# A change to a kernel

A Trainium2 kernel in raw Bass. Each change is traced through the code before it is run; then its result is given, and at the end why.

## The inputs

From the reference program:

~~~python
kernel_name = 'mk_prb_d1_jaxref_r4_b0a03f'
~~~

The reference program's inputs, by name, type and shape:

~~~text
L0_attn_x: float32 [1, 4096, 256]
L0_attn_Wq: float32 [256, 256]
L0_attn_Wk: float32 [256, 256]
L0_attn_Wv: float32 [256, 256]
L0_ffn_gate_w: float32 [8, 256]
L0_ffn_gate_b: float32 [8]
L0_ffn_w1: float32 [8, 256, 352]
L0_ffn_b1: float32 [8, 352]
L0_ffn_w3: float32 [8, 256, 352]
L0_ffn_b3: float32 [8, 352]
L0_ffn_w2: float32 [8, 352, 256]
L0_ffn_b2: float32 [8, 256]
L0_ffn_sw1: float32 [256, 352]
L0_ffn_sb1: float32 [352]
L0_ffn_sw3: float32 [256, 352]
L0_ffn_sb3: float32 [352]
L0_ffn_sw2: float32 [352, 256]
L0_ffn_sb2: float32 [256]
~~~

## The kernel

This version passes the check below. Parts that the changes do not touch are left out, as marked.

~~~python
import concourse.bass as bass
from concourse import mybir
from contextlib import ExitStack
T = 4096
D = 256
H = 16
HD = D // H
E = 8
NS = E + 1
F = 352
P = 128
EPS = 1e-5
NT = T // P
QC = 512
CH = 256
NCH = T // QC
TPC = QC // P
TPU = CH // P
DT = D // P
NJ = 2 * DT
NP_ = 2
SROW = 3 * HD
ROWS = SROW + NP_
SHIFT = 2 * HD
HALF = P // 2
ENERGY_SCALE = 1.0 / 16.0
BOUND_LIMIT = 40.0 * 16.0
SB = 3
NPB = 8
SETTLE = 10
QCH = 4
KB = 4
KTB = NT // KB
GS = 2 * NT
GH = 2 * GS
SWEEPS = 2 * H
VC = HD + 1
VW = 32
FT = [128, 128, 96]
VE = D + E
HEAD0_K = 8 * 16
HEAD_K = 4 * 16
HEAD_Q = 16 * 16
TOP = 2
ST = (TOP * T + E * (CH - 1)) // CH
SH = T // CH
UNITS = SH + ST
SA = 8
SZ = SA + ST
FIRST_VALUES = 12
FIRST_GROUPS = 2 * FIRST_VALUES + 3
UNIT_VALUES = 18
UNIT_GROUPS = 2 * UNIT_VALUES
TANH_AT = 39
JOINS = 5
SCATTERS = 3
LATE_LOADS = {0: 2, 1: 3, 3: 4, 6: 5, 11: 6, 16: 7}
BL = 32
NB_ = QC // BL
ROW_LOADS = 4
W13 = 2 * DT * F
W2C = 3 * D
GB = 3
GATHER_FROM = FIRST_GROUPS + SZ * UNIT_GROUPS + 24
GATHER_STEP = 3
X_LOADS = (0, 4, 8, 16, 24, NT)
WARM = 20
FIRST = NCH // 2
XRING = 4
PAIRS = NT // 2
SIDE_PAIR = 5
LATE_PAIR = 10
INNER = PAIRS - 2
LN_GROUPS = ((0, 4), (4, 8), (8, 12), (12, 16), (16, 24), (24, NT))
LN_LOAD = (0, 1, 2, 2, 3, 4)
def shared(u):
    return u < SA or SZ <= u < UNITS
def routed(u):
    return SA <= u < SZ
def width(u):
    return min(CH, BL * (SZ - u)) if routed(u) else CH
def part_of_tokens(u):
    return u if u < SA else u - ST
def unit_start(u):
    return FIRST_GROUPS + u * UNIT_GROUPS
def shared_loads(u):
    return sum(1 for v in range(u + 1) if shared(v) and v % 2 == u % 2)
def key_job(c):
    return 4 * c if c < FIRST else 4 * FIRST + DT * (c - FIRST)
def query_job(c):
    return 4 * c + DT if c < FIRST else 4 * FIRST + DT * c
def pair_bank(n):
    if n >= INNER:
        return 6
    if n < LATE_PAIR:
        return 0 if n < SIDE_PAIR else 4
    return 2 * ((n - LATE_PAIR) % 3)
def late_bank(m):
    return 2 + m % 3
def score_buffer(turn, g):
    return (turn * GH + g) % SB
def prob_slot(g):
    return g % NPB
def layer_program(nc, x, wqT, wkT, wvT, gT, gate_b, w1, w3, w2, b13, b2, ident, hones, prefix, ones, steps_c, out):
# ... lines 105 to 109 left out
    ALU = mybir.AluOpType
    ACT = mybir.ActivationFunctionType
    AX = mybir.AxisListType.X
    ds = bass.ds
    ctx = ExitStack()
    with ctx:
        def sb(name, shape, dt):
            return ctx.enter_context(nc.sbuf_tensor(name, shape, dt))
        def sem(name):
            return ctx.enter_context(nc.semaphore(name))
        qk_parts = nc.dram_tensor("qk_parts", (NP_, 2 * D, T), f32, kind="Internal").ap()
        qshift_parts = nc.dram_tensor("qshift_parts", (NP_, H, T), f32, kind="Internal").ap()
        xnT_rows = nc.dram_tensor("xnT_rows", (D, T), f32, kind="Internal").ap()
        slot_x = nc.dram_tensor("slot_x", (ST * CH, D), f32, kind="Internal").ap()
        slot_y = nc.dram_tensor("slot_y", (ST * CH, D), f32, kind="Internal").ap()
# ... lines 125 to 158 left out
        with ExitStack() as fallback:
            q_every = fallback.enter_context(nc.sbuf_tensor("q_every", [P, T], f32r))
            q_tile = fallback.enter_context(nc.sbuf_tensor("q_tile", [P, P], f32r))
        with ExitStack() as front:
            first_cols = front.enter_context(nc.sbuf_tensor("first_cols", [P, 3072], f32))
            wqk_lo = front.enter_context(nc.sbuf_tensor("wqk_lo", [P, 2, DT, D], f32r))
            wqk_hi = front.enter_context(nc.sbuf_tensor("wqk_hi", [P, 2, DT, D], f32r))
            wvg_lo = front.enter_context(nc.sbuf_tensor("wvg_lo", [P, DT, VE], f32r))
            wvg_hi = front.enter_context(nc.sbuf_tensor("wvg_hi", [P, DT, VE], f32r))
# ... lines 168 to 171 left out
        with ExitStack() as stage:
            x_parts = stage.enter_context(nc.sbuf_tensor("x_parts", [P, XRING * 2 * DT * QC], f32r))
            part_a = stage.enter_context(nc.sbuf_tensor("part_a", [P, 2 * NP_ * DT * QC], f32))
            x_full = stage.enter_context(nc.sbuf_tensor("x_full", [P, 2 * DT * QC], f32))
            part_q = stage.enter_context(nc.sbuf_tensor("part_q", [P, NP_ * DT * QC], f32))
# ... lines 177 to 216 left out
        PS = ctx.enter_context(nc.psum_tensor("PS", [P, 8 * QC], f32))
        def bank(b, n=1):
            return PS[:, b * QC:(b + n) * QC]
# ... lines 220 to 335 left out
        N_CONST = 4
        N_CONST2 = 6
        def stored(c):
            return (c // 2 + 1) * (16 * NP_)
        F_BANK = 6
        O_BANK = 7
        def f_half(w):
            return PS[:, F_BANK * QC + w * CH:F_BANK * QC + (w + 1) * CH]
        q_cols = qk_parts.rearrange("s p (w c i r n) -> s p w c i r n", w=2, c=QCH, i=2, r=2)
        shift_cols = qshift_parts.rearrange("s h (w c i r n) -> s h w c i r n", w=2, c=QCH, i=2, r=2)
        def load_q_rows(queue, h, sweep, landed):
            for r in range(2):
                for i in range(2):
                    dst = q_ring[r * HALF:r * HALF + ROWS, sweep, i * QC:(i + 1) * QC].bitcast(f32)
                    for s in range(2):
                        queue.dma_start(dst[s * HD:(s + 1) * HD], q_cols[s, ds(h * HD, HD), sweep, :, i, r, :]).then_inc(landed, 16)
                    queue.dma_start(dst[SHIFT + NP_:ROWS], q_cols[0, ds(h * HD, HD), sweep, :, i, r, :]).then_inc(landed, 16)
        def load_q_shift(queue, h, sweep, landed):
            for r in range(2):
                for i in range(2):
                    dst = q_ring[r * HALF + SHIFT:r * HALF + SHIFT + NP_, sweep, i * QC:(i + 1) * QC].bitcast(f32)
                    queue.dma_start(dst, shift_cols[:, ds(h, 1), sweep, :, i, r, :].rearrange("s h c n -> (s h) c n")).then_inc(landed, 16)
        def store_shift(queue, half):
            rows = slice(half * HALF, (half + 1) * HALF)
            cols = slice(half * T // 2, (half + 1) * T // 2)
            for s in range(NP_):
                queue.wait_ge(s_s1, NP_ * half + s + 1)
                queue.dma_start(qshift_parts[s, :, cols].rearrange("h (c t) -> c h t", c=FIRST), spart[rows, s, :].bitcast(f32)).then_inc(s_sst[half], 16)
        block = ctx.enter_context(nc.Block())
        @block.sync
        def _(sp):
            def load_x(i):
                lo, hi = X_LOADS[i], X_LOADS[i + 1]
                sp.dma_start(resid[:, lo:hi, :], x_v[:, lo:hi, :]).then_inc(s_x[i], 16)
# ... lines 370 to 384 left out
            def load_k_chunk(n):
                for r in range(2):
                    dst = k_stack[r * HALF:r * HALF + ROWS, n * QC:(n + 1) * QC].bitcast(f32)
                    sp.dma_start(dst[0:SHIFT],
                                 qk_parts[0, D:D + HD, n * QC:(n + 1) * QC].unsqueeze(0).to_broadcast([2, HD, QC])).then_inc(s_k[n // 2], 16)
                    sp.dma_start(dst[SHIFT + NP_:ROWS], qk_parts[1, D:D + HD, n * QC:(n + 1) * QC]).then_inc(s_k[n // 2], 16)
            def load_k_rows(h, i):
                cols = slice(i * KTB * P, (i + 1) * KTB * P)
                for r in range(2):
                    dst = k_stack[r * HALF:r * HALF + ROWS, cols].bitcast(f32)
                    sp.dma_start(dst[0:SHIFT],
                                 qk_parts[0, ds(D + h * HD, HD), cols].unsqueeze(0).to_broadcast([2, HD, KTB * P])).then_inc(s_k[i], 16)
                    sp.dma_start(dst[SHIFT + NP_:ROWS], qk_parts[1, ds(D + h * HD, HD), cols]).then_inc(s_k[i], 16)
            x_rows = xnT_rows.rearrange("(t p) n -> p t n", p=P)
            def store_keys(c):
                for s, ready in enumerate((s_hi, s_res)):
                    sp.wait_ge(ready, key_job(c) + DT)
                    sp.dma_start(store_v[s][:, DT:2 * DT, c * QC:(c + 1) * QC], key_part[c % 2][:, s, :, :].bitcast(f32)).then_inc(s_kst[c % 2], 16)
            def store_queries(c):
                for s, ready in enumerate((s_hi, s_res)):
                    sp.wait_ge(ready, query_job(c) + DT)
                    landed = s_qst[c % 2] if c < FIRST else s_qlate[c - FIRST]
                    sp.dma_start(store_v[s][:, 0:DT, c * QC:(c + 1) * QC], query_part[c][:, s, :, :].bitcast(f32)).then_inc(landed, 16)
# ... lines 408 to 454 left out
            def expert_of(u):
                if shared(u):
                    return 0
                if u == SA:
                    sp.wait_ge(s_pos, 2)
                return sp.value_load(tile_slot[0:1, u - SA:u - SA + 1], min_val=1, max_val=E)
            def load_up(u):
                sp.wait_ge(s_w13, u)
                if u >= 2:
                    sp.wait_ge(s_prod, 3 * (u - 1))
                slot = expert_of(u)
                sp.dma_start(w13_raw[:, 0, :, :], w1[ds(slot, 1), :, :].rearrange("e (t p) n -> p (e t) n", p=P)).then_inc(s_w13r, 16)
                sp.dma_start(w13_raw[:, 1, :, :], w3[ds(slot, 1), :, :].rearrange("e (t p) n -> p (e t) n", p=P)).then_inc(s_w13r, 16)
                sp.dma_start(bias_sb[:, u % 2, :], b13[ds(slot, 1), :, :].rearrange("e p n -> (e p) n")).then_inc(s_b[u % 2], 16)
            def load_down(u):
                if u == 0:
                    sp.wait_ge(s_wz, 1)
                else:
                    sp.wait_ge(s_w2, u)
                slot = expert_of(u)
                sp.dma_start(w2_raw[:, 0:2, :], w2[ds(slot, 1), 0:2 * P, :].rearrange("e (t p) n -> p (e t) n", p=P)).then_inc(s_w2r, 16)
                sp.dma_start(w2_raw[0:FT[2], 2, :], w2[ds(slot, 1), 2 * P:F, :].rearrange("e p n -> (e p) n")).then_inc(s_w2r, 16)
                sp.dma_start(w2_raw[FT[2]:FT[2] + 1, 2, :], b2[ds(slot, 1), :]).then_inc(s_w2r, 16)
            def load_slots(u):
                sp.wait_ge(s_xboth, u - 1)
                if u == SA:
                    for half in range(2):
                        sp.wait_ge(s_scat[half], 16 * TPU * TOP * SH // 2)
                rows = slot_x[(u - SA) * CH:(u - SA + 1) * CH, :].rearrange("(b r) (t g c) -> g r t b c", r=BL, t=DT, c=BL)
                for g in range(P // BL):
                    dst = slot_in[g * BL:(g + 1) * BL, u % 2, :].rearrange("p (t b c) -> p t b c", t=DT, c=BL)
                    sp.dma_start(dst, rows[g]).then_inc(s_slots[u % 2], 16)
            def next_queries(h, sweep):
                sp.wait_ge(s_scores, h * GH + (sweep + 1) * GS + sweep * SETTLE)
                load_q_rows(sp, h + 1, sweep, s_q[sweep])
                load_q_shift(sp, h + 1, sweep, s_q[sweep])
            def next_keys(h, i):
                sp.wait_ge(s_scores, h * GH + GS + 2 * KTB * (i + 1) + (SETTLE if i == KB - 1 else 0))
                load_k_rows(h + 1, i)
            def zero_rows(lo, hi):
                for i in range(lo, hi):
                    sp.wait_ge(s_scores, 10 + i)
                    sp.dma_start(slot_x[i * CH:(i + 1) * CH, :].rearrange("(p a) d -> p (a d)", p=P), zeros[:, :]).then_inc(s_zst, 16)
            loaded = [0]
            def head_loads(limit):
                while loaded[0] < 6 * (H - 1):
                    h, n = loaded[0] // 6, loaded[0] % 6
                    if h * GH + GS + (0, 16, 32, 48, 64 + SETTLE, 64 + SETTLE)[n] >= limit:
                        return
                    if n == 0:
                        next_queries(h, 0)
                    elif n < 5:
                        next_keys(h, n - 1)
                    else:
                        next_queries(h, 1)
                    loaded[0] += 1
# ... lines 511 to 527 left out
            head_loads(H * GH)
            sp.wait_ge(s_resid, SH + SWEEPS - 2)
            for c in range(QCH):
                sp.wait_ge(s_used, (c + 1) * TPC)
                sp.dma_start(out_v[:, c * TPC:(c + 1) * TPC, :], resid[:, c * TPC:(c + 1) * TPC, :]).then_inc(s_out, 16)
            for c in range(QCH, NCH):
                sp.wait_ge(s_used, (c + 1) * TPC)
                sp.wait_ge(s_yc, SZ + 2 * (c - QCH) + 2)
                sp.dma_start(out_v[:, c * TPC:(c + 1) * TPC, 0:D - HD], resid[:, c * TPC:(c + 1) * TPC, 0:D - HD]).then_inc(s_out, 16)
            sp.wait_ge(s_resid, SH + SWEEPS)
            for c in range(QCH, NCH - 2):
                sp.dma_start(out_v[:, c * TPC:(c + 1) * TPC, D - HD:D], resid[:, c * TPC:(c + 1) * TPC, D - HD:D]).then_inc(s_out, 16)
            sp.wait_ge(s_out, 16 * (NCH + QCH))
        @block.tensor
        def _(pe):
# ... lines 543 to 549 left out
            def turn_first():
                for t in range(TPC):
                    pe.wait_ge(s_first, t + 1)
                    for dt in range(DT):
                        last = pe.transpose(bank(dt)[:, t * P:(t + 1) * P], xn[:, 0, t, dt * P:(dt + 1) * P], ident_sb[:, :])
                last.then_inc(s_tr, 1)
                turned[0] += 1
            def turn_xn(c):
                pe.wait_ge(s_xn, c)
                if c:
                    pe.wait_ge(s_xt, DT * c)
                    pe.wait_ge(s_xh, DT * c)
                if paired[0]:
                    pe.wait_ge(s_vc, min(paired[0], SIDE_PAIR))
                for dt in range(DT):
                    for t in range(TPC):
                        last = pe.transpose(bank(dt)[:, t * P:(t + 1) * P], xn[:, c % 2, t, dt * P:(dt + 1) * P], ident_sb[:, :])
                last.then_inc(s_tr, 1)
                turned[0] += 1
            def first_project(w, i):
                for dt in range(DT):
                    pe.wait_ge(s_xt, dt + 1)
                    cols = xfull[:, 0, dt, :]
                    if w == 0:
                        cols = cols.rearrange("p (t j r) -> p j t r", t=TPC, j=QCH)
                    last = pe.matmul(bank(4 - 2 * w + i), wqk[:, w, dt, i * P:(i + 1) * P], cols, start=(dt == 0), stop=(dt == DT - 1))
                last.then_inc(s_qk, 1)
            def project(c, w, i, b):
                cols = slice(i * P, (i + 1) * P)
                def moving(buf, dt):
                    return buf[:, dt, :] if w else buf[:, dt, :].rearrange("p (t j r) -> p j t r", t=TPC, j=QCH)
# ... lines 581 to 589 left out
            def keys(c, i):
                if c == 1 and i == 0:
                    pe.wait_ge(s_wl, 1)
                pe.wait_ge(s_res, key_job(c - 1) + i + 1)
                project(c, 1, i, 2 + i)
            def queries(c, i):
                pe.wait_ge(s_res, query_job(c - 1) + i + 1)
                project(c, 0, i, 4 + i)
            def late_queries(c, i):
                m = (c - FIRST) * DT + i
                pe.wait_ge(s_res, key_job(NCH - 1) + m + 1 if m < DT else query_job(FIRST) + m - 2)
                if m == 2:
                    pe.wait_ge(s_vc, LATE_PAIR)
                project(c, 0, i, late_bank(m))
            def key_norms(c):
                pe.wait_ge(s_sq, key_job(c) + DT)
                own = slice(P - H - H * c, 2 * P - H - H * c)
                for dt in range(DT):
                    last = pe.matmul(bank(7), hones_b[:, dt, own], sq[:, 1, dt, :],
                                     start=(c == 0 and dt == 0), stop=(c == NCH - 1 and dt == DT - 1))
                last.then_inc(s_nk, 1)
            def query_norms(c):
                pe.wait_ge(s_sq, query_job(c) + DT)
                own = slice(P - H - H * c, 2 * P - H - H * c)
                for dt in range(DT):
                    last = pe.matmul(bank(6 if c < FIRST else 5), hones_b[:, dt, own], sq[:, 0, dt, :],
                                     start=(c % FIRST == 0 and dt == 0), stop=(c % FIRST == FIRST - 1 and dt == DT - 1))
                last.then_inc(s_nq, 1)
# ... lines 618 to 667 left out
                    query_norms(FIRST - 1)
                if c < NCH - 1:
                    turn_xn(c + 1)
                if c == FIRST:
                    value_rows(5)
                keys(c, 1)
                value_rows(c + 2)
                key_norms(c)
            late_queries(4, 0)
            late_queries(4, 1)
            pe.wait_ge(s_mk, 1)
            pe.transpose(bank(7)[0:1, 0:P], kmax[:, 0:1], ident_sb[:, :]).then_inc(s_kt, 1)
            late_queries(5, 0)
            query_norms(4)
            late_queries(5, 1)
            pe.wait_ge(s_krow, 1)
            pe.matmul(bank(7)[:, P:P + 1], krow[0:1, 0:P], ones_sb[0:1, 0:1], start=True, stop=True).then_inc(s_kb, 1)
            late_queries(6, 0)
            query_norms(5)
            late_queries(6, 1)
            late_queries(7, 0)
            query_norms(6)
            late_queries(7, 1)
            value_rows(10)
            query_norms(7)
            value_rows(11)
            pe.wait_ge(s_gcol, 1)
            pe.transpose(bank(6)[0:1, 0:P], qbound[:, 1:2], ident_sb[:, :]).then_inc(s_grow, 1)
            for n in range(12, INNER):
                value_rows(n)
            pe.wait_ge(s_kone, 2)
            pe.wait_ge(s_flag, 1)
            flag = pe.value_load(flag_i[0:1, 0:1], min_val=0, max_val=1)
            with pe.If(flag):
                pe.wait_ge(s_vc, INNER)
                pe.wait_ge(s_qzero, 1)
                with pe.Fori(0, H) as h:
                    pe.wait_ge(s_gload, h * 64 + 64)
                    pe.sem_inc(s_pass, 1)
                    with pe.Fori(0, NT) as t:
                        pe.wait_ge(s_gq, h * NT + t + 1)
                        for half in range(2):
                            for n in range(4):
                                col = (4 * half + n) * QC
                                last = pe.matmul(bank(4 * half + n), q_tile[0:ROWS, :], k_stack[0:ROWS, col:col + QC],
                                                 start=True, stop=True)
                            last.then_inc(s_gs, 1)
                        pe.wait_ge(s_gr, h * (2 * NT) + (t * 2 + 2))
                        pe.sem_inc(s_pass, 1)
                pe.wait_ge(s_loop, H * NT)
                for t in range(NT):
                    last = pe.transpose(PS[0:H, t * P:(t + 1) * P], nmax[:, t, :], ident_sb[:, :])
                last.then_inc(s_gt, 1)
                pe.wait_ge(s_shift, NCH)
                pe.wait_ge(s_again, 4 * 16)
            def scores(h, turn, g):
                sweep, i = g // GS, g % 2
                kt = g % GS // 2
                if g % GS == 0:
                    if h == 0 and sweep == 0:
                        pe.wait_ge(s_qfirst, HEAD_Q)
                    else:
                        pe.wait_ge(s_q[sweep], (h + sweep) * HEAD_Q)
                if sweep == 0 and kt % KTB == 0 and i == 0:
                    pe.wait_ge(s_k[kt // KTB], h * HEAD_K + HEAD0_K)
                for r in range(2):
                    rows = slice(r * HALF, r * HALF + ROWS)
                    last = pe.matmul(bank(2 * score_buffer(turn, g) + r), k_stack[rows, kt * P:(kt + 1) * P],
                                     q_ring[rows, sweep, i * QC:(i + 1) * QC], start=True, stop=True)
                last.then_inc(s_scores, 1)
            def values(h, sweep, kt):
                n = h * 2 + sweep
                if kt == 0 and n:
                    pe.wait_ge(s_osb, n)
                if sweep == 0 and kt % KTB == 0:
                    pe.wait_ge(s_vh, h * KB + (kt // KTB + 1))
                for j in range(QCH):
                    slot = prob_slot(sweep * GS + 2 * kt + j // 2)
                    last = pe.matmul(bank(O_BANK)[VW * j:VW * (j + 1), :], v_head[:, kt, :],
                                     probs[:, slot, (j % 2) * QC:(j % 2 + 1) * QC], start=(kt == 0), stop=(kt == NT - 1))
                if kt == NT - 1:
                    last.then_inc(s_pv, 1)
                elif sweep == 1 and kt % KTB == KTB - 1:
                    last.then_inc(s_pvb, 1)
            def up(u, j, w):
                n = 0
                for dt in range(DT):
                    for a, b in ((w13_hi, x_hi), (w13_hi, x_lo), (w13_lo, x_hi)):
                        last = pe.matmul(f_half(w)[0:FT[j], 0:width(u)], a[u % 2][:, w, dt, j * P:j * P + FT[j]],
                                         b[:, dt * CH:dt * CH + width(u)], start=(n == 0), stop=(n == 3 * DT - 1))
                        n += 1
                return last
            def down(u, t):
                n = 0
                own = min(P, width(u) - t * P)
                for j in range(3):
                    rows = FT[j] + (j == 2)
                    for a, b in ((hid_hi, w2_hi), (hid_hi, w2_lo), (hid_lo, w2_hi)):
                        last = pe.matmul(f_half(t)[0:own, :], a[0:rows, j, t * P:t * P + own], b[0:rows, j, :], start=(n == 0), stop=(n == 8))
                        n += 1
                if (t + 1) * P >= width(u):
                    last.then_inc(s_y, 1)
            def up_both(u, j):
                if u >= UNITS:
                    return
                if j == 2 and u == 0:
                    pe.wait_ge(s_prc, 1)
                if j == 0 and u > 0:
                    pe.wait_ge(s_prod, 3 * u)
                if j == 0:
                    pe.wait_ge(s_w13, u + 1)
                    pe.wait_ge(s_xboth, u + 1)
                if j == 1 or (j == 2 and u == 0):
                    pe.wait_ge(s_prod, 3 * u + j)
                if j == 2 and u > 0:
                    pe.wait_ge(s_yc, u)
                up(u, j, 0)
                up(u, j, 1).then_inc(s_ab, 1)
            def down_tile(u, t):
                if u < 0 or t * P >= width(u):
                    return
                if t == 0:
                    if u + 1 < UNITS:
                        pe.wait_ge(s_prod, 3 * u + 5)
                    pe.wait_ge(s_w2, u + 1)
                    pe.wait_ge(s_hlo, u + 1)
                down(u, t)
            issued = [0, 0, 0]
            def next_scores(count):
                for n in range(issued[0], issued[0] + count):
                    if n < SB:
                        pe.wait_ge(s_vc, INNER)
                    if n >= SB:
                        pe.wait_ge(s_exp, n - SB + 1)
                        issued[2] = max(issued[2], n - SB + 1)
                    if n < H * GH:
                        scores(n // GH, n // GH, n % GH)
                issued[0] += count
            def next_values(count):
                for m in range(issued[1], issued[1] + count):
                    if issued[2] < 2 * m + 2:
                        pe.wait_ge(s_exp, 2 * m + 2)
                        issued[2] = 2 * m + 2
                    values(m // GS, m // NT % 2, m % NT)
                issued[1] += count
            def count_choices():
                pe.wait_ge(s_prod, 2)
                pe.wait_ge(s_mask, 1)
                cm = chosen[:, :, :].rearrange("p t e -> p (t e)")
                pe.matmul(bank(F_BANK)[:, 0:NT * E], prefix_sb[:, :], cm, start=True, stop=True)
                pe.matmul(bank(F_BANK)[:, NT * E:2 * NT * E], ones_sb[:, :], cm, start=True, stop=True).then_inc(s_pre, 1)
            def unit(u):
                next_scores(2)
                up_both(u, 0)
                next_scores(2)
                next_values(2)
                next_scores(3)
                up_both(u, 1)
                next_scores(2)
                next_values(2)
                next_scores(3)
                next_values(2)
                next_scores(3)
                next_values(2)
                next_scores(3)
                if u == 0:
                    count_choices()
                down_tile(u - 1, 0)
                down_tile(u - 1, 1)
                next_scores(3)
                next_values(2)
                next_scores(3)
                next_values(2)
                next_scores(3)
                next_values(2)
                next_scores(2)
                up_both(u, 2)
                next_scores(3)
                next_values(2)
                next_scores(3)
                next_values(2)
                next_scores(1)
            next_scores(SB)
            value_rows(INNER)
            next_scores(2)
            value_rows(INNER + 1)
            next_scores(2)
            pe.wait_ge(s_vin, 2)
            next_values(1)
            for n in range(2):
                next_scores(1)
                next_values(1)
            while issued[1] < FIRST_VALUES:
                next_scores(2)
                next_values(1)
            for u in range(UNITS):
                unit(u)
            for n in range(6):
                next_scores(2)
                next_values(1)
            next_scores(2)
            down_tile(UNITS - 1, 0)
            down_tile(UNITS - 1, 1)
            next_values(1)
            while issued[1] < SWEEPS * NT:
                next_scores(2)
                next_values(1)
        @block.scalar
        def _(act):
            def root(g):
                lo, hi = LN_GROUPS[g]
                act.wait_ge(s_var, g + 1)
                nc.scalar.activation(ln_t[:, 1, lo:hi], ln_t[:, 0, lo:hi], ACT.Sqrt).then_inc(s_std, 1)
            def take_tokens(c):
                act.wait_ge(s_tr, c + 1)
                if c >= 2:
                    act.wait_ge(s_xd[c % 2], 16 * (c // 2))
                    act.wait_ge(s_xl, c - 1)
                for dt in range(DT):
                    nc.scalar.activation(xh[c % XRING][:, dt, :], bank(dt), ACT.Copy).then_inc(s_xh, 1)
                    nc.scalar.activation(xfull[:, c % 2, dt, :], bank(dt), ACT.Copy).then_inc(s_xt, 1)
            def take_first():
                act.wait_ge(s_tr, 1)
                for dt in range(DT):
                    nc.scalar.activation(xfull[:, 0, dt, :], bank(dt), ACT.Copy).then_inc(s_xt, 1)
                for dt in range(DT):
                    nc.scalar.activation(xh[0][:, dt, :], bank(dt), ACT.Copy).then_inc(s_xh, 1)
            def split_keys(c, i):
                if i == 0 and c >= 2:
                    act.wait_ge(s_kst[c % 2], stored(c - 2))
                if i == 0 and c:
                    act.wait_ge(s_nk, c)
                b = 2 + i
                act.wait_ge(s_qk, key_job(c) + i + 1)
                nc.scalar.activation(key_part[c % 2][:, 0, i, :], bank(b), ACT.Copy).then_inc(s_hi, 1)
                nc.scalar.activation(sq[:, 1, i, :], bank(b), ACT.Square).then_inc(s_sq, 1)
            def split_queries(c, i):
                if i == 0 and 2 <= c < 6:
                    act.wait_ge(s_qst[c % 2], stored(c - 2))
                if i == 0 and c == 6:
                    act.wait_ge(s_kst[1], stored(7))
                if i == 0 and c == 7:
                    act.wait_ge(s_kst[0], stored(6))
                if i == 0 and c:
                    act.wait_ge(s_nq, c)
                b = 4 + i if c < FIRST else late_bank((c - FIRST) * DT + i)
                act.wait_ge(s_qk, query_job(c) + i + 1)
                nc.scalar.activation(query_part[c][:, 0, i, :], bank(b), ACT.Copy).then_inc(s_hi, 1)
                nc.scalar.activation(sq[:, 0, i, :], bank(b), ACT.Square).then_inc(s_sq, 1)
            def keep_values(n):
                if n == 12:
                    act.wait_ge(s_qlate[0], 16 * NP_)
                act.wait_ge(s_v, n + 1)
                src = bank(pair_bank(n), 2).rearrange("p (i n) -> p i n", i=2)
                nc.scalar.activation(v_all[:, 2 * n:2 * n + 2, :], src[:, :, 0:VE], ACT.Copy).then_inc(s_vc, 1)
            root(0)
            take_first()
            root(1)
            act.wait_ge(s_const, 16 * N_CONST)
            nc.scalar.activation(wqk_hi[:, :, :, :], wqk, ACT.Copy).then_inc(s_wh, 1)
            split_keys(0, 0)
            split_keys(0, 1)
            take_tokens(1)
            split_queries(0, 0)
            split_queries(0, 1)
            root(2)
            act.wait_ge(s_const2, 16 * N_CONST2)
            nc.scalar.activation(wvg_hi[:, :, :], wvg, ACT.Copy).then_inc(s_vwh, 1)
            for c in range(1, FIRST):
                split_keys(c, 0)
                if c == 3:
                    root(4)
                split_keys(c, 1)
                if c > 1:
                    keep_values(2 * c - 3)
                split_queries(c, 0)
                take_tokens(c + 1)
                split_queries(c, 1)
                if c == 1:
                    root(3)
                keep_values(2 * c - 2)
            for c in range(FIRST, NCH):
                split_keys(c, 0)
                if c < NCH - 1:
                    take_tokens(c + 1)
                if c == FIRST:
                    keep_values(5)
                split_keys(c, 1)
                if c == FIRST:
                    root(5)
                    act.wait_ge(s_nq, FIRST)
                    nc.scalar.activation(qnorm[0:HALF, :], bank(6)[0:HALF, :], ACT.Sqrt).then_inc(s_qn, 1)
                keep_values(c + 2)
            split_queries(4, 0)
            split_queries(4, 1)
            split_queries(5, 0)
            split_queries(5, 1)
            act.wait_ge(s_kb, 1)
            nc.scalar.activation(kmax[:, 1:2], bank(7)[:, P:P + 1], ACT.Sqrt).then_inc(s_kroot, 1)
            split_queries(6, 0)
            split_queries(6, 1)
            split_queries(7, 0)
            split_queries(7, 1)
            keep_values(10)
            act.wait_ge(s_nq, NCH)
            nc.scalar.activation(qnorm[HALF:P, :], bank(5)[HALF:P, :], ACT.Sqrt).then_inc(s_qn, 1)
            nc.scalar.activation(rec[0:1, 0:1], ident_sb[0:1, 0:1], ACT.Exp)
            for n in range(11, INNER):
                keep_values(n)
            def tanh(u):
                act.wait_ge(s_prod, 3 * u + 3)
                if u:
                    act.wait_ge(s_hlo, u)
                nc.scalar.activation(hid[:, :, 0:width(u)], prod[u % 2][:, :, 0:width(u)], ACT.Tanh).then_inc(s_tanh, 1)
            for h in range(H):
                for g in range(GH):
                    if h == 0 and g == 5:
                        act.wait_ge(s_v, PAIRS)
                    if h == 0 and g == 6:
                        for half in range(2):
                            act.wait_ge(s_sst[half], 16 * NP_)
                    if h == 0 and g == 8:
                        act.wait_ge(s_lg_m, 1)
                        nc.scalar.activation(sc, bi, ACT.Exp).then_inc(s_lg_e, 1)
                    act.wait_ge(s_scores, h * GH + (g + 1))
                    nc.scalar.activation(probs[:, prob_slot(g), :], bank(2 * score_buffer(h, g), 2), ACT.Exp,
                                         scale=ENERGY_SCALE).then_inc(s_exp, 1)
                    u, place = divmod(h * GH + g - FIRST_GROUPS - TANH_AT, UNIT_GROUPS)
                    if place == 0 and 0 <= u < UNITS:
                        tanh(u)
            act.wait_ge(s_resid, SH + SWEEPS)
            for c in range(NCH - 2, NCH):
                nc.scalar.dma_start(out_v[:, c * TPC:(c + 1) * TPC, D - HD:D], resid[:, c * TPC:(c + 1) * TPC, D - HD:D]).then_inc(s_out, 16)
        @block.gpsimd
        def _(pool):
            nc.gpsimd.memset(hones_b[:, :, :], 0.0).then_inc(s_hb, 1)
            pool.wait_ge(s_xn, NCH - 1)
            nc.gpsimd.memset(v_head[:, :, :], 0.0).then_inc(s_ones, 1)
            pool.wait_ge(s_ones, 1)
            for r in range(2):
                nc.gpsimd.memset(k_stack[r * HALF + SHIFT:r * HALF + SHIFT + NP_, :].bitcast(f32), 1.0).then_inc(s_kone, 1)
                pool.wait_ge(s_kone, r + 1)
            nc.gpsimd.memset(v_head[:, :, HD:HD + 1], 1.0).then_inc(s_ones, 1)
            pool.wait_ge(s_ones, 2)
            for half in range(2):
                pool.wait_ge(s_qst[half], stored(FIRST - 2 + half))
            load_q_rows(nc.gpsimd, 0, 0, s_qfirst)
            store_shift(nc.gpsimd, 0)
            pool.wait_ge(s_sst[0], 16 * NP_)
            load_q_shift(nc.gpsimd, 0, 0, s_qfirst)
            pool.wait_ge(s_qlate[1], 16 * NP_)
            nc.gpsimd.memset(w2_raw[FT[2]:P, 2, :], 0.0).then_inc(s_wz, 1)
            pool.wait_ge(s_wz, 1)
            nc.gpsimd.memset(zeros[:, :], 0.0).then_inc(s_zero, 1)
            pool.wait_ge(s_zero, 1)
            def load_shared(u):
                if u >= 2:
                    pool.wait_ge(s_xboth, u - 1)
                nc.gpsimd.dma_start(slot_in[:, u % 2, :].rearrange("p (t n) -> p t n", t=DT),
                                    xnT_rows[:, part_of_tokens(u) * CH:(part_of_tokens(u) + 1) * CH].rearrange("(t p) n -> p t n", p=P)).then_inc(s_xin[u % 2], 16)
            def row_load(u):
                if u >= 2:
                    pool.wait_ge(s_scat[u % 2], 16 * TPU * TOP * (u // 2))
                rows = y_sb[:, u % 2, :].rearrange("p (t d) -> p t d", t=TPU)
                nc.gpsimd.dma_start(rows, x[0, u * CH:(u + 1) * CH, :].rearrange("(t p) d -> p t d", p=P)).then_inc(s_xs[u % 2], 16)
            def scatter(u):
                pool.wait_ge(s_scores, unit_start(1 + u // SCATTERS) + 4 + 10 * (u % SCATTERS))
                rows = y_sb[:, u % 2, :].rearrange("p (t d) -> p t d", t=TPU)
                pool.wait_ge(s_xs[u % 2], 16 * (u // 2 + 1))
                for t in range(TPU):
                    tile = u * TPU + t
                    last = nc.gpsimd.tensor_scalar(rows[:, t, :], rows[:, t, :], mv[:, tile, 0:1], rstd[:, tile:tile + 1],
                                                   ALU.subtract, ALU.mult)
                last.then_inc(s_xrow, 1)
                pool.wait_ge(s_xrow, u + 1)
                for t in range(TPU):
                    for k in range(TOP):
                        nc.gpsimd.indirect_dma_start(
                            out=slot_x, out_offset=bass.IndirectOffsetOnAxis(ap=pos[:, u * TPU + t, k:k + 1], axis=0),
                            in_=rows[:, t, :], in_offset=None).then_inc(s_scat[u % 2], 16)
                        if t == 0 and k == 0 and u + 1 < SH:
                            row_load(u + 1)
            def store_y(u):
                pool.wait_ge(s_yc, u + 1)
                nc.gpsimd.dma_start(slot_y[(u - SA) * CH:(u - SA + 1) * CH, :].rearrange("(t p) d -> p t d", p=P),
                                    y_sb[:, u % 2, :].rearrange("p (t d) -> p t d", t=TPU)).then_inc(s_yst[u % 2], 16)
            for half in range(2):
                pool.wait_ge(s_xd[half], 16 * FIRST)
            load_shared(0)
            load_shared(1)
            for u in range(SZ + 1):
                if u + 2 < SA or u + 2 in (SZ, SZ + 1):
                    load_shared(u + 2)
                if u == 0:
                    pool.wait_ge(s_pos, 1)
                    row_load(0)
                    pool.wait_ge(s_zst, 16 * ST)
                for v in range(SCATTERS * u, min(SCATTERS * (u + 1), SH)):
                    scatter(v)
                if routed(u - 1):
                    store_y(u - 1)
            pool.wait_ge(s_yst[0], 16 * ((ST + 1) // 2))
            pool.wait_ge(s_yst[1], 16 * (ST // 2))
            for c in range(NT):
                b = c % GB
                if c in LATE_LOADS:
# ... lines 1074 to 1082 left out
        def _(dve):
            steps = [0]
            def link(ins):
                steps[0] += 1
                ins.then_inc(s_dve, 1)
                dve.wait_ge(s_dve, steps[0])
            V = nc.vector
            V.memset(o_t[:, :, :], 0.0).then_inc(s_warm, 1)
            def variances(g):
                lo, hi = LN_GROUPS[g]
                dve.wait_ge(s_x[LN_LOAD[g]], 16)
                for t in range(lo, hi):
                    last = V.bn_stats(stats[:, t, :], resid[:, t, :])
                link(last)
                for t in range(lo, hi):
                    last = V.bn_aggr(mv[:, t, :], stats[:, t, :])
                link(last)
                V.tensor_scalar(ln_t[:, 0, lo:hi], mv[:, lo:hi, 1], EPS, None, ALU.add).then_inc(s_var, 1)
            def deviations(g):
                lo, hi = LN_GROUPS[g]
                dve.wait_ge(s_var, g + 1)
                dve.wait_ge(s_std, g + 1)
                link(V.reciprocal(rstd[:, lo:hi], ln_t[:, 1, lo:hi]))
                link(V.tensor_tensor(ln_t[:, 2, lo:hi], rstd[:, lo:hi], rstd[:, lo:hi], ALU.mult))
                link(V.tensor_tensor(ln_t[:, 2, lo:hi], ln_t[:, 2, lo:hi], ln_t[:, 0, lo:hi], ALU.mult))
                link(V.tensor_scalar(ln_t[:, 2, lo:hi], ln_t[:, 2, lo:hi], -0.5, 1.5, ALU.mult, ALU.add))
                link(V.tensor_tensor(rstd[:, lo:hi], rstd[:, lo:hi], ln_t[:, 2, lo:hi], ALU.mult))
            def normalise(c):
                if c >= 2:
                    dve.wait_ge(s_tr, c - 1)
                for t in range(TPC):
                    tile = c * TPC + t
                    last = V.tensor_scalar(xn[:, c % 2, t, :], resid[:, tile, :], mv[:, tile, 0:1], rstd[:, tile:tile + 1],
                                           ALU.subtract, ALU.mult)
                    if c == 0:
                        last.then_inc(s_first, 1)
                if c:
                    last.then_inc(s_xn, 1)
            def tokens_low(c):
                for dt in range(DT):
                    dve.wait_ge(s_xt, DT * c + dt + 1)
                    dve.wait_ge(s_xh, DT * c + dt + 1)
                    last = V.tensor_tensor(xl[c % XRING][:, dt, :], xfull[:, c % 2, dt, :], xh[c % XRING][:, dt, :].bitcast(f32), ALU.subtract)
                last.then_inc(s_xl, 1)
            def key_rest(c, i):
                dve.wait_ge(s_sq, key_job(c) + i + 1)
                buf = key_part[c % 2]
                V.tensor_tensor(buf[:, 1, i, :], bank(2 + i), buf[:, 0, i, :].bitcast(f32), ALU.subtract).then_inc(s_res, 1)
            def query_rest(c, i):
                dve.wait_ge(s_sq, query_job(c) + i + 1)
                buf = query_part[c]
                b = 4 + i if c < FIRST else late_bank((c - FIRST) * DT + i)
                V.tensor_tensor(buf[:, 1, i, :], bank(b), buf[:, 0, i, :].bitcast(f32), ALU.subtract).then_inc(s_res, 1)
# ... lines 1136 to 1197 left out
            def shift_rows(half):
                rows = slice(half * HALF, (half + 1) * HALF)
                dve.wait_ge(s_qn, half + 1)
                V.tensor_scalar(spart[rows, 0, :], qnorm[rows, :], kmax[rows, 2:3], None, ALU.mult).then_inc(s_s1, 1)
                dve.wait_ge(s_s1, NP_ * half + 1)
                V.scalar_tensor_tensor(spart[rows, 1, :], qnorm[rows, :], kmax[rows, 2:3], spart[rows, 0, :].bitcast(f32),
                                       ALU.mult, ALU.subtract).then_inc(s_s1, 1)
# ... lines 1205 to 1248 left out
            def copy_v(h, i):
                tiles = slice(i * KTB, (i + 1) * KTB)
                V.tensor_copy(v_head[:, tiles, 0:HD], v_all[:, tiles, ds(h * HD, HD)]).then_inc(s_vh, 1)
            dve.wait_ge(s_ones, 2)
            def keep_inner(n):
                dve.wait_ge(s_v, n + 1)
                src = bank(pair_bank(n), 2).rearrange("p (i n) -> p i n", i=2)
                V.tensor_copy(v_all[:, 2 * n:2 * n + 2, :], src[:, :, 0:VE]).then_inc(s_vin, 1)
# ... lines 1257 to 1265 left out
            def bc(ap):
                return ap.unsqueeze(2).to_broadcast([P, NT, E])
            def over_tokens(ap):
                return ap.unsqueeze(1).to_broadcast([P, NT, E])
# ... lines 1270 to 1301 left out
                def tiles_above(lo, dst):
                    link(V.tensor_scalar(over, cnt, -float(lo), None, ALU.add))
                    link(V.tensor_tensor(cmp_sz[:, :, :], over.unsqueeze(2).to_broadcast([P, E, E]),
                                         steps_sb[:, E:2 * E].unsqueeze(1).to_broadcast([P, E, E]), ALU.is_gt))
                    link(V.reduce_sum(dst, cmp_sz[:, :, :], axis=AX))
# ... lines 1307 to 1321 left out
            def places():
                start, rest, jump = (sizes[:, i, :] for i in (4, 7, 8))
                link(V.tensor_tensor(at, cum, ranks[:, 1, :, :], ALU.subtract))
                link(V.tensor_tensor(at, at, ranks[:, 0, :, :], ALU.add))
                link(V.tensor_tensor(t1, at, over_tokens(rest), ALU.is_ge))
                link(V.tensor_tensor(t1, t1, over_tokens(jump), ALU.mult))
                link(V.tensor_tensor(at, at, over_tokens(start), ALU.add))
                link(V.tensor_tensor(at, at, t1, ALU.add))
                for k, oh in enumerate((oh1, oh2)):
                    link(V.tensor_tensor(t1, at, oh, ALU.mult))
                    link(V.reduce_sum(posf[:, :, k], t1, axis=AX))
                V.tensor_copy(pos[:, :, :], posf[:, :, :]).then_inc(s_pos, 1)
            def experts_of_tiles():
                end, rank = (sizes[:, i, :] for i in (2, 6))
                tiles = steps_sb[0:1, 2 * E:2 * E + ST].unsqueeze(2).to_broadcast([1, ST, E])
                link(V.tensor_tensor(tile_c[:, :, :], tiles, end[0:1, :].unsqueeze(1).to_broadcast([1, ST, E]), ALU.is_ge))
                link(V.reduce_sum(tile_f[:, :], tile_c[:, :, :], axis=AX))
                link(V.scalar_tensor_tensor(tile_f[:, :], tile_c[:, :, E - 1], -float(E), tile_f[:, :], ALU.mult, ALU.add))
                link(V.tensor_tensor(tile_c[:, :, :], tiles, rank[0:1, :].unsqueeze(1).to_broadcast([1, ST, E]), ALU.is_equal))
                link(V.tensor_tensor(tile_c[:, :, :], tile_c[:, :, :],
                                     steps_sb[0:1, 2 * E:3 * E].unsqueeze(1).to_broadcast([1, ST, E]), ALU.mult))
                link(V.reduce_sum(tile_r[:, :], tile_c[:, :, :], axis=AX))
                link(V.scalar_tensor_tensor(tile_f[:, :], tile_r[:, :], 1.0, tile_f[:, :], ALU.add, ALU.add))
                V.tensor_copy(tile_slot[:, :], tile_f[:, :]).then_inc(s_pos, 1)
            changed = [0]
            def resid_written(ins):
                changed[0] += 1
                ins.then_inc(s_resid, 1)
            def take_output(n):
                dve.wait_ge(s_pv, n + 1)
                V.transpose(o_t[:, :, :].rearrange("p b d -> p (b d)"), bank(O_BANK)).then_inc(s_osb, 1)
            def add_output(n):
                h, sweep = n // 2, n % 2
                dve.wait_ge(s_osb, n + 1)
                V.reciprocal(rec[:, :], o_t[:, :, HD]).then_inc(s_loop_a, 1)
                dve.wait_ge(s_loop_a, n + 1)
                V.tensor_tensor(o_n[:, :, :], o_t[:, :, 0:HD], rec[:, :].unsqueeze(2).to_broadcast([P, NB_, HD]),
                                ALU.mult).then_inc(s_norm, 1)
                dve.wait_ge(s_norm, n + 1)
                dve.wait_ge(s_resid, changed[0])
                dst = resid[:, sweep * NT // 2:(sweep + 1) * NT // 2, h * HD:(h + 1) * HD]
                resid_written(V.tensor_tensor(dst, dst, o_n[:, :, :], ALU.add))
                assert n != SWEEPS - 2 or changed[0] == SH + SWEEPS - 2
            def next_v(h, i):
                if i < KB - 1:
                    dve.wait_ge(s_pvb, h * (KB - 1) + (i + 1))
                else:
                    dve.wait_ge(s_pv, h * 2 + 2)
                copy_v(h + 1, i)
            def gate(u, j):
                if j == 0:
                    dve.wait_ge(s_b[u % 2], (u // 2) * 16 + 16)
                dve.wait_ge(s_ab, 3 * u + j + 1)
                V.tensor_scalar(gate_in[0:FT[j], 0:width(u)], f_half(0)[0:FT[j], 0:width(u)], bias_sb[0:FT[j], u % 2, j:j + 1], 0.5,
                                ALU.add, ALU.mult).then_inc(s_gin, 1)
            def product(u, j):
                dve.wait_ge(s_gin, 3 * u + j + 1)
                V.scalar_tensor_tensor(prod[u % 2][0:FT[j], j, 0:width(u)], f_half(1)[0:FT[j], 0:width(u)], bias_sb[0:FT[j], u % 2, 3 + j:4 + j],
                                       gate_in[0:FT[j], 0:width(u)], ALU.add, ALU.mult).then_inc(s_prod, 1)
            def hidden(u):
                dve.wait_ge(s_tanh, u + 1)
                V.scalar_tensor_tensor(hid[:, :, 0:width(u)], hid[:, :, 0:width(u)], 1.0, prod[u % 2][:, :, 0:width(u)], ALU.add, ALU.mult).then_inc(s_hid, 1)
            def hidden_hi(u):
                dve.wait_ge(s_hid, u + 1)
                own = slice(0, width(u))
                V.tensor_copy(hid_hi[:, 0:2, own], hid[:, 0:2, own])
                V.tensor_copy(hid_hi[0:FT[2], 2, own], hid[0:FT[2], 2, own]).then_inc(s_hhi, 1)
            def hidden_lo(u):
                dve.wait_ge(s_hhi, u + 1)
                own = slice(0, width(u))
                V.tensor_tensor(hid_lo[:, 0:2, own], hid[:, 0:2, own], hid_hi[:, 0:2, own].bitcast(f32), ALU.subtract)
                V.tensor_tensor(hid_lo[0:FT[2], 2, own], hid[0:FT[2], 2, own], hid_hi[0:FT[2], 2, own].bitcast(f32),
                                ALU.subtract).then_inc(s_hlo, 1)
            def up_hi(u):
                dve.wait_ge(s_w13r, 32 * (u + 1))
                V.tensor_copy(w13_hi[u % 2][:, :, :, :], w13_raw[:, :, :, :]).then_inc(s_w13h, 1)
            def up_lo(u):
                dve.wait_ge(s_w13h, u + 1)
                V.tensor_tensor(w13_lo[u % 2][:, :, :, :], w13_raw[:, :, :, :], w13_hi[u % 2][:, :, :, :].bitcast(f32), ALU.subtract).then_inc(s_w13, 1)
            def down_hi(u):
                dve.wait_ge(s_w2r, 48 * (u + 1))
                V.tensor_copy(w2_hi[:, :, :], w2_raw[:, :, :]).then_inc(s_w2h, 1)
            def down_lo(u):
                dve.wait_ge(s_w2h, u + 1)
                V.tensor_tensor(w2_lo[:, :, :], w2_raw[:, :, :], w2_hi[:, :, :].bitcast(f32), ALU.subtract).then_inc(s_w2, 1)
            def turn_tokens(u):
                dve.wait_ge(s_slots[u % 2], 16 * ROW_LOADS * ((u - SA) // 2 + 1))
                V.transpose(x_t[:, :], slot_in[:, u % 2, :]).then_inc(s_tt, 1)
            def tokens_hi(u):
                if shared(u):
                    dve.wait_ge(s_xin[u % 2], 16 * shared_loads(u))
                else:
                    dve.wait_ge(s_tt, u - SA + 1)
                dve.wait_ge(s_ab, 3 * u)
                V.tensor_copy(x_hi[:, :], slot_in[:, u % 2, :] if shared(u) else x_t[:, :]).then_inc(s_xhi, 1)
            def tokens_lo(u):
                dve.wait_ge(s_xhi, u + 1)
                V.tensor_tensor(x_lo[:, :], slot_in[:, u % 2, :] if shared(u) else x_t[:, :], x_hi[:, :].bitcast(f32),
                                ALU.subtract).then_inc(s_xboth, 1)
# ... lines 1421 to 1434 left out
            def combine():
                c = joined[0]
                joined[0] += 1
                b = c % GB
                dve.wait_ge(s_got[b], (c // GB + 1) * (16 * TOP))
                dve.wait_ge(s_resid, changed[0])
                row = resid[:, c, :]
                V.scalar_tensor_tensor(row, got[b][:, 0, :], weight[:, c, 0:1], row, ALU.mult, ALU.add).then_inc(s_sum, 1)
                dve.wait_ge(s_sum, c + 1)
                V.scalar_tensor_tensor(row, got[b][:, 1, :], weight[:, c, 1:2], row, ALU.mult, ALU.add).then_inc(s_used, 1)
                dve.wait_ge(s_used, c + 1)
            def after_values(m):
                n, kt = (m - 1) // NT, (m - 1) % NT + 1
                if kt == 2 and n:
                    if n % 2 == 0:
                        next_v(n // 2 - 1, KB - 1)
                    add_output(n - 1)
                if kt == NT:
                    take_output(n)
                elif n % 2 == 1 and n < SWEEPS - 1 and kt % KTB == 0:
                    next_v(n // 2, kt // KTB - 1)
            def join(u, count):
                for n in range(count if u >= SZ + 2 else 0):
                    if joined[0] < NT:
                        combine()
# ... lines 1460 to 1521 left out
            while joined[0] < NT:
                combine()
            for m in range(FIRST_VALUES + (UNITS + 1) * UNIT_VALUES + 2, SWEEPS * NT + 2, 2):
                after_values(m)
            add_output(SWEEPS - 1)
def kernel(**inputs):
    import numpy as np
# ... lines 1529 to 1532 left out
    def columns(shared, routed):
        b = np.concatenate([shared[None], routed], 0)
        full = np.zeros((NS, 3 * P), b.dtype)
        full[:, :F] = b
        return full.reshape(NS, 3, P).transpose(0, 2, 1)
    def slots(shared, routed):
        return np.concatenate([shared[None], routed], 0)
# ... lines 1540 to 1554 left out
    aps = [nc.dram_tensor("in_" + n, v.shape, mb.dt.from_np(v.dtype), kind="ExternalInput").ap() for n, v in arrays.items()]
    out = nc.dram_tensor("out_0", (1, T, D), mb.dt.float32, kind="ExternalOutput").ap()
# ... lines 1557 to 1560 left out
~~~

## The check

Each version is built for the chip and then run in the instruction-level simulator with its race detector on. The run must end, and the outputs must be finite and agree with the reference within bounds. A version can fail by a data race, a semaphore race, a deadlock, NaN or inf, wrong values, a read of memory that it has not written, or a refusal by the build. The simulator fills memory that was never written with NaN and refuses most reads of bytes that still belong to an earlier tile. The race detector takes semaphore waits and drains, with what follows from them, as order. Queue order serves between TensorE's matmuls and transposes, except in the row-tile case below; on another engine it does not order a compute instruction's write after an earlier compute instruction's read, whatever the distance. It also counts as data races, when nothing orders them, two engines on one PSUM bank and 32-partition quadrant, reads included; two matmuls from different row tiles of one tiling mode into one bank and quadrant; and two Pool instructions in which different Q7 cores both read or both write the same 16 partitions, the cores being counted from each operand's start partition. A wait on an engine's compute instruction covers its earlier compute instructions. Most reads of SBUF or PSUM bytes last written under another tensor's name are refused, padding included.

## Change 1, to the kernel above

~~~diff
--- before.py
+++ after.py
@@ -865,12 +865,13 @@
             for n in range(6):
                 next_scores(2)
                 next_values(1)
-            next_scores(2)
+            next_scores(3)
             down_tile(UNITS - 1, 0)
             down_tile(UNITS - 1, 1)
+            next_scores(1)
             next_values(1)
             while issued[1] < SWEEPS * NT:
-                next_scores(2)
+                next_scores(min(2, SWEEPS * GS + SB - issued[0]))
                 next_values(1)
         @block.scalar
         def _(act):
~~~

### Trace

1. The diff has one file and three small edits in the tail of the tensor block, after the last `unit(u)`.
   - `next_scores(2)` becomes `next_scores(3)` ahead of `down_tile(UNITS - 1, 0)`. It touches score banks 0–5, `s_exp` waits and `s_scores` increments.
   - A `next_scores(1)` is added between the last `down_tile` and `next_values(1)`, with the same banks and semaphores.
   - The drain loop asks for `min(2, SWEEPS * GS + SB - issued[0])` groups instead of 2.

2. Starting counts. ST = (8192 + 2040)//256 = 39, SH = 16, UNITS = 55. Ahead of the units `issued` is 27 groups and 12 values. One unit issues 2+2+3+2+3+3+3+3+3+3+2+3+3+1 = 36 groups and 18 values. After 55 units the counts are 2007 and 1002; after `for n in range(6)` they are 2019 and 1008. The old tail went to 2021, then 15 trips to 2051 and 1024. Groups 2048–2050 are waits only, because `if n < H * GH` skips the matmuls.

3. Does the new tail issue every group and value? The 3+1 groups give 2023, and one value gives 1009. SWEEPS*GS + SB = 2048 + 3 = 2051. Trip 0: min(2, 28) = 2, to 2025. Trip 7: from 2037, min(2, 14) = 2. Trip 13: from 2049, min(2, 2) = 2, to 2051. Trip 14: min(2, 0) = 0, then the last value, m = 1023. All 2048 groups and 1024 values are issued, and the total of 2051 is unchanged.

4. Are the score buffers free in time? `score_buffer` gives n % 3, and `pe.wait_ge(s_exp, n - SB + 1)` precedes each group. Group 2021 waits for 2019, meaning the Exp of group 2018 has finished reading that buffer. Group 2022 waits for 2020. Each wait belongs to its own n, so running further ahead of the values does not weaken it.

5. Could Exp overwrite a `probs` slot that `values` still reads? Slot is n % 8, and no direct wait on values precedes the Exp; the cover is `act.wait_ge(s_scores, h * GH + (g + 1))`, which carries the tensor instructions issued earlier. Group n therefore needs values (n-8)//2 issued before it.
   - Group 2021 needs 1006; 0–1007 are issued.
   - Group 2022 needs 1007, which is issued.
   - Trip k issues 2023+2k and 2024+2k. The second needs 1008+k, and exactly 0 to 1008+k have been issued. At k = 0, group 2024 needs 1008, which was issued just before the loop.
   - The last real group, 2047 (k = 12), needs 1019; 1020 is issued.
   The margin falls to nothing but is never negative. The TensorE page says matmuls start and complete in program order, so the increment on the group's last matmul covers those values.

6. Do the values still find their probabilities? Value 1008 needs `s_exp` at 2018; group 2022 has already waited for 2020, so skipping the wait through `issued[2]` is right. Value 1023 needs 2048. Group 2050 waits for exactly that on trip 13, so trip 14 needs no wait even with zero groups.

7. Can the earlier groups form a cycle with the final `down_tile`? It waits for `s_w2` at 55 and `s_hlo` at 55. tanh(54) is placed after group 27 + 39 + 54*36 = 2010, before the Exps in question, and none of those Exps waits for the down product. Value 1007 still precedes the down matmuls, so `s_pv` and `s_pvb` progress seen by the vector queue there is as before. The vector lines left out around the last units cannot be read, but the values' order against `down_tile` has not moved.

8. Do the moved groups outrun operands? Groups 2021 and 2022 are h = 15, g = 101 and 102, sweep 1. Its query wait was at g = 64, and no key reload follows for h = 15. The last reload, `next_queries(14, 1)`, waits for group 1930, already past.

9. Do banks collide? Scores use 0–5 (row tiles r = 0 and 1 in separate banks), `down` uses bank 6 and `values` bank 7. The added neighbours share no bank.

10. Weighing: no fault was found. The riskiest access is the Exp of group 2024 writing slot 0, last read by value 1008; `next_values(1)` before the loop and the `s_scores` wait close it. A pass is forecast.

Verdict before the run: it passes the check (chance of passing: 95 in 100).

### Result

The version passed the check.

## Why change 1 passed

A near version deadlocked:

~~~text
DeadlockException: Deadlock detected!
simulate(): machine quiescent with 8 timeline(s) still parked — deadlock:
  The program has branches, so an instruction said to be still to come may never run.
  Core 0: PE is stuck at I-18141 (EventSemaphore, just before kernel.py:746): s_exp (Sem165) is 2048 and must be >= 2049. Everything found on this core that adds to it has run; ACT I-22638 (Activation, kernel.py:994) is the last in program order.
  Core 0: DVE is stuck at I-26735 (StreamTranspose, kernel.py:1353): s_pv (Sem167) is 31 and must be >= 32. PE I-18145 (Matmult, kernel.py:746) would add 1, but comes 4 instructions after I-18141, where PE is stuck.
[cut]
~~~

From that version to this one:

~~~diff
--- before.py
+++ after.py
@@ -872,5 +872,5 @@
             next_values(1)
             while issued[1] < SWEEPS * NT:
-                next_scores(2)
+                next_scores(min(2, SWEEPS * GS + SB - issued[0]))
                 next_values(1)
         @block.scalar
~~~

The easiest place to break is the count of score groups in the drain loop. Before the tail, `issued` stands at 2019 groups and 1008 values. The 3 + 1 groups and one value make 2023 and 1009, so 15 trips remain for 1024 values. At two groups a trip they would reach 2053.

The code's rule decides: group n first runs `pe.wait_ge(s_exp, n - SB + 1)`, even when `if n < H * GH` skips the matmuls, and the scalar loop increments `s_exp` only H * GH = 2048 times. The largest satisfiable n is therefore 2050. `min(2, SWEEPS * GS + SB - issued[0])` stops at 2051 groups: the fifteenth trip asks for none and issues only value 1023.

The near version asked for 2. Its message shows `s_exp` at 2048 with 2049 needed, which is n = 2051. The increment taking `s_pv` to 32 comes 4 instructions later, so the vector engine parks too.

Running ahead also thins the `probs` cover. Group 2024 reuses the slot value 1008 read, and that value is issued by `next_values(1)` before the loop. The Exp's `s_scores` wait then covers it, since the check says a wait on an engine's compute instruction covers its earlier compute instructions.

The trace in hindsight. The forecast was right. Step 3 decided it: 2023 groups after the new lines, 2051 after trip 13, then `min(2, 0) = 0` while value 1023 is still issued. Step 5 closed the other real risk: in trip k the second group needs value 1008+k, and exactly 0 to 1008+k are issued.



Step 3 checked that everything is issued but did not spell out that a 2052nd group would hang; step 6 supplies the limit, since group 2050 waits for 2048. Step 7 left the vector lines around the last units unread; the pass shows in simulation that they do not block the new order. What the chip does is not run.

To carry over. When score groups are moved ahead in a software pipeline, recount the drain loop: check that the last wait, including those of groups issued without matmuls, does not exceed the total of increments, and that each reused slot's reader is issued before the group whose wait covers it.
